# A change to a kernel

A Trainium2 kernel in raw Bass. Each change is traced through the code before it is run; then its result is given, and at the end why.

## The inputs

From the reference program:

~~~python
kernel_name = 'mk_early_fusion_d1_tok_img768_r4_8b5317'
~~~

The reference program's inputs, by name, type and shape:

~~~text
x: float32 [32, 3, 224, 224]
txt: float32 [32, 128, 192]
L0_tok_pl_w: float32 [192, 3, 16, 16]
L0_tok_pl_b: float32 [192]
L0_tok_pl_dw: float32 [192, 1, 3, 3]
L0_tok_pl_pw: float32 [192, 192, 1, 1]
L0_tok_pl_pwb: float32 [192]
L0_tok_pg_w1: float32 [192, 768, 1, 1]
L0_tok_pg_b1: float32 [192]
L0_tok_pg_dw: float32 [192, 1, 3, 3]
L0_tok_pg_pw: float32 [192, 192, 1, 1]
L0_tok_pg_pwb: float32 [192]
L0_tok_pg_w2: float32 [192, 192, 1, 1]
L0_tok_pg_b2: float32 [192]
L0_tok_alpha: float32 [1, 192, 1, 1]
L0_tok_f1_dw: float32 [192, 1, 3, 3]
L0_tok_f1_pw: float32 [192, 192, 1, 1]
L0_tok_f1_pwb: float32 [192]
L0_tok_f2_dw: float32 [192, 1, 3, 3]
L0_tok_f2_pw: float32 [192, 192, 1, 1]
L0_tok_f2_pwb: float32 [192]
L0_tok_f3_dw: float32 [192, 1, 3, 3]
L0_tok_f3_pw: float32 [192, 192, 1, 1]
L0_tok_f3_pwb: float32 [192]
L0_tok_ln_g: float32 [192]
L0_tok_ln_b: float32 [192]
L0_tok_cls: float32 [1, 1, 192]
L0_attn_qw1: float32 [192, 192]
L0_attn_qb1: float32 [192]
L0_attn_qw2: float32 [192, 192]
L0_attn_qb2: float32 [192]
L0_attn_kw1: float32 [192, 192]
L0_attn_kb1: float32 [192]
L0_attn_kw2: float32 [192, 192]
L0_attn_kb2: float32 [192]
L0_attn_vw1: float32 [192, 192]
L0_attn_vb1: float32 [192]
L0_attn_vw2: float32 [192, 192]
L0_attn_vb2: float32 [192]
L0_attn_ln_w: float32 [192]
L0_attn_ln_b: float32 [192]
L0_ffn_w_in: float32 [1024, 192]
L0_ffn_g_in: float32 [192]
L0_ffn_w_out: float32 [192, 512]
L0_ffn_g_out: float32 [512]
~~~

## The kernel

This version passes the check below. Parts that the changes do not touch are left out, as marked.

~~~python
# ... lines 1 to 6 stand in the diff
ALU = mybir.AluOpType
ACT = mybir.ActivationFunctionType
AXX = mybir.AxisListType.X
P = 128
D = 192
DB = D - P
IMAGES, SIDE, PATCH, CHANNELS = 32, 14, 16, 3
PAIRS = IMAGES // 2
N_PATCH = SIDE * SIDE
N_TXT = 128
T = 1 + N_PATCH + N_TXT
TILES = 3
ROWS = [P, P, T - 2 * P]
K_EMBED = CHANNELS * PATCH * PATCH
KC = K_EMBED // P
HID = 512
SPAN = 64
SEAM = P + SPAN - 1
LN_EPS, RMS_EPS, Q_EPS = 1e-5, 1e-6, 1e-5
# ... lines 26 to 30 left out
PW_ = SIDE + 2
PAD_A = (2 * SIDE + 3) * PW_
PAD_B = PW_ * PW_
ROWS_A = 2 * SIDE + 1
# ... lines 35 to 40 stand in the diff
COLS = 2 * len(VECTORS) + 2 * TAPS * len(DWS)
BROADS = ["f3_pwb", "ln_g", "ln_b", "vb2", "attn_ln_w", "attn_ln_b", "g_in"]
SQUARES = ["pl_pw", "pg_pw", "pg_w2", "f1_pw", "f2_pw", "qw1", "kw1", "vw1", "qw2", "kw2"]
# ... lines 44 to 47 left out
EMB_BB, EMB_GA, EMB_LA = range(3)
EMBS = 3
# ... lines 50 to 52 left out
PW_F1, PW_F2, PW_F3 = range(3)
PWS = 3
NT = 2 * TILES
# ... lines 56 to 62 stand in the diff
def last(pair):
    return pair == PAIRS - 1
def tiles_of(f):
    return NF + (f in LEFT)
def tile_no(f, n):
    return f * NF + sum(x < f for x in LEFT) + n
def last_tile(f):
    return f, tiles_of(f) - 1
def left_rows(f):
    return 2 * SPARE * (f - (LEFT[0] if f > LEFT[0] else -1))
def rows_of(f, n):
    return P if n < NF else left_rows(f)
def stores_of(f, n):
    return 1 if n not in (2, NF) else 2 if n == 2 else left_rows(f) // SPARE
TILE_LIST = [(f, n) for f in range(PAIRS) for n in range(tiles_of(f))]
def stores_before(g, parity):
    return 16 * sum(stores_of(*TILE_LIST[i]) for i in range(parity, g, 2))
def build(nc, xt, txt, cls, squares, f3w, v2w, plw, w1w, haar, cols, broads, gout, win, wout, mask,
          ident, out):
    ctx = ExitStack()
    with ctx:
        def sb(name, shape, dt=F32):
            return ctx.enter_context(nc.sbuf_tensor(name, shape, dt))
        def sem(name):
            return ctx.enter_context(nc.semaphore(name))
# ... lines 88 to 90 left out
        w_emb = sb("w_emb", [P, KC, EMBS, P])
# ... lines 92 to 96 left out
        c_gout = sb("c_gout", [P, HID])
# ... lines 98 to 101 left out
        w_in32 = sb("w_in32", [P, 2, 2 * HID])
        w_out32 = sb("w_out32", [P, 4, D])
        w_in = sb("w_in", [P, 2, 2 * HID], BF16)
        w_out = sb("w_out", [P, 4, D], BF16)
        c_mhalf = sb("c_mhalf", [P, NT])
        c_ones = sb("c_ones", [P, P])
        c_ws = sb("c_ws", [P, 10])
        x_sb = sb("x_sb", [P, KC, 2 * N_PATCH])
        padA = [sb(f"padA{i}", [P, PAD_A]) for i in range(3)]
        padB = [sb(f"padB{i}", [P, PAD_B]) for i in range(3)]
        accA = [sb(f"accA{i}", [P, ACC_A]) for i in range(2)]
        accB = [sb(f"accB{i}", [P, ACC_B]) for i in range(2)]
        prod = [early[:, :].rearrange("p (k n) -> p k n", k=TAPS), sb("prod", [P, TAPS, N_PATCH])]
        locA, locB = sb("locA", [P, 2 * N_PATCH]), sb("locB", [P, N_PATCH])
        mixA, mixB = sb("mixA", [P, 2 * N_PATCH]), sb("mixB", [P, N_PATCH])
# ... lines 117 to 123 stand in the diff
        xh = sb("xh", [P, TILES, 3 * P])
        xT = sb("xT", [P, 3, T])
        hq, hk, hv = sb("hq", [P, 3, T]), sb("hk", [P, 3, T]), sb("hv", [P, 3, T])
        q2 = sb("q2", [P, 4, T])
        k2 = sb("k2", [P, 3, T])
        v_sb = sb("v_sb", [P, TILES, 2, D])
        sc0 = sb("sc0", [P, 2, 2 * P])
        sc1 = sb("sc1", [P, 2, P + ROWS[2]])
# ... lines 132 to 146 stand in the diff
        xq = sb("xq", [P, 2, P], BF16)
        th = sb("th", [P, HID])
        ya = sb("ya", [P, HID])
        y_f = sb("y_f", [P, HID])
        sq_f = sb("sq_f", [P, HID])
        yg = sb("yg", [P, HID])
        r2 = sb("r2", [P, HID])
        yq = sb("yq", [P, 4, P], BF16)
        s2 = sb("s2", [P, 8])
        dq2 = [sb(f"dq2_{i}", [P, 1]) for i in range(2)]
        o_sb = [sb(f"o_sb{i}", [P, D]) for i in range(2)]
# ... lines 158 to 169 stand in the diff
        s_wq = sem("s_wq")
        s_fold = sem("s_fold")
        s_foldev = sem("s_foldev")
        x_loaded = sem("x_loaded")
        emb_full, emb_out = sem("emb_full"), sem("emb_out")
        e_tap, h_tap = sem("e_tap"), sem("h_tap")
        e_mul, h_mul = sem("e_mul"), sem("h_mul")
        e_sum, h_sum = sem("e_sum"), sem("h_sum")
        e_pw, h_pw = sem("e_pw"), sem("h_pw")
        g_act, glob_saved, loc_saved, f1_act = sem("g_act"), sem("glob_saved"), sem("loc_saved"), sem("f1_act")
        h_mixed, r_added = sem("h_mixed"), sem("r_added")
        z_step = sem("z_step")
        z_aff = sem("z_aff")
        tok_h, cls_put, txt_loaded = sem("tok_h"), sem("cls_put"), sem("txt_loaded")
        ln1 = sem("ln1")
        hb_done = sem("hb_done")
        stats_seen = sem("stats_seen")
        x_normed, y_normed, z_normed = sem("x_normed"), sem("y_normed"), sem("z_normed")
        at_full = sem("at_full")
        at_act = sem("at_act")
        v_ready, sc_masked = sem("v_ready"), sem("sc_masked")
        a6 = sem("a6")
        y_scaled, h2_ready = sem("y_scaled"), sem("h2_ready")
        f1s = sem("f1s")
        f_tr1, f_xq, f_in, f_th, f_y = sem("f_tr1"), sem("f_xq"), sem("f_in"), sem("f_th"), sem("f_y")
        f_ss, f_yg, f_s2, f_tr2, f_yq = sem("f_ss"), sem("f_yg"), sem("f_s2"), sem("f_tr2"), sem("f_yq")
        f_o, f_out = sem("f_o"), sem("f_out")
        rs_z, rs_1, rs_o, rs_f, rr_f, rr_h = (sem(x) for x in ("rs_z", "rs_1", "rs_o", "rs_f", "rr_f", "rr_h"))
        f_e = sem("f_e")
        r1_ready, r2_ready = sem("r1_ready"), sem("r2_ready")
        stored = [sem("stored0"), sem("stored1")]
        taken, joined = sem("taken"), sem("joined")
# ... lines 202 to 212 left out
        def inner_A(t, img):
            lo = (1 + img * (SIDE + 1)) * PW_
            return t[:, lo:lo + SIDE * PW_].rearrange("p (r c) -> p r c", c=PW_)[:, :, 1:1 + SIDE]
        def inner_B(t, lo=0, hi=P):
            return t[lo:hi, PW_:PW_ + SIDE * PW_].rearrange("p (r c) -> p r c", c=PW_)[:, :, 1:1 + SIDE]
        def grid(ap):
            return ap.rearrange("p (r c) -> p r c", c=SIDE)
        def tap_view(t, rows, k):
            lo = (k // 3) * PW_
            return t[:, lo:lo + rows * PW_].rearrange("p (r c) -> p r c", c=PW_)[:, :, k % 3:k % 3 + SIDE]
# ... lines 223 to 245 left out
        HALF = (slice(0, DB), slice(DB, P))
        ACC = {G_: 1, L_: 1, F1_: 0, F2_: 0, F3_: 0}
        EARLY = [(t_haar, haar), (w_glob, w1w), (c_col[:], cols),
                 (w_emb[:, :, EMB_LA, :], plw[:, :, 0:P]), (w_emb[:, :, EMB_BB, 0:DB], plw[:, :, P:D])]
        CONSTS = [(w_sq[:], squares), (w_in32[:], win), (w_out32[:], wout), (c_row[:], broads),
                  (w_f3[:], f3w), (w_v2[:], v2w), (c_gout[:], gout), (c_mask[:], mask), (c_id[:], ident)]
# ... lines 252 to 258 stand in the diff
        N_ZERO = len(FILL)
        def all_turns(turn):
            for it in range(PAIRS + DEPTH - 1):
# ... lines 262 to 264 left out
        def _(sp):
# ... lines 266 to 269 left out
            def store(f, n):
                at = tile_no(f, n) % 2
                sp.wait_ge(f_out, tile_no(f, n) + 1)
# ... lines 273 to 292 left out
            def load_txt(b):
# ... lines 294 to 296 left out
                for img in range(2):
                    sp.dma_start(h_sb[ROWS[2]:P, img * TILES + 1, :],
                                 txt[b * 2 + img, 0:P - ROWS[2], :]).then_inc(txt_loaded, 16)
                    sp.dma_start(h_sb[0:ROWS[2], img * TILES + 2, :],
                                 txt[b * 2 + img, P - ROWS[2]:N_TXT, :]).then_inc(txt_loaded, 16)
            def load_cls(b):
                sp.wait_ge(tok_h, (b + 1) * 2)
                for img in range(2):
                    sp.dma_start(h_sb[0:1, img * TILES, :], cls).then_inc(cls_put, 16)
# ... lines 306 to 324 left out
            for dst, src in EARLY:
                sp.dma_start(dst, src).then_inc(s_early, 16)
            load_x(0)
            for dst, src in CONSTS:
                sp.dma_start(dst, src).then_inc(s_cst, 16)
# ... lines 330 to 334 left out
        def _(pe):
# ... lines 336 to 352 left out
            def embed_chunk(pair, m, ks):
                if m == 0 and ks[0] == 0:
                    pe.wait_ge(x_loaded, pair * 16 + 16)
                if ks[0] == 0 and not (first(pair) and m == 0):
# ... lines 357 to 375 left out
            def mlp_wide(a, name, u0, src):
                w = w_sq[:, SQUARES.index(name)]
                dst = [pT[(u0 + c) % 2][:, 0:T] for c in range(2)]
# ... lines 379 to 383 left out
                for c in range(2):
                    mm(dst[c], w[HALF[c], B0A + c, :], src[HALF[c], 2, :], start=False, stop=True).then_inc(at_full, 1)
            def mlp_half(a, name, u0, src):
                w = w_sq[:, SQUARES.index(name)]
                dst = pT[(u0 + 2) % 2][:, 0:T]
# ... lines 389 to 391 left out
                mm(dst, w[:, BB, :], src[:, 2, :], start=False, stop=True).then_inc(at_full, 1)
# ... lines 393 to 400 left out
            def values(a, t):
# ... lines 402 to 405 left out
                for img in range(2):
                    dst = pT[(U_V2 + t) % 2][0:n, img * D:(img + 1) * D]
# ... lines 408 to 410 left out
            def scores(a, img):
# ... lines 412 to 415 left out
                for t, n in ((0, SEAM), (1, P + ROWS[2]), (2, ROWS[2])):
                    dst = pT[(U_SC + img) % 2][0:ROWS[t], at:at + n]
# ... lines 418 to 422 left out
            def mixed_values(a, i):
# ... lines 424 to 429 left out
                for j, (img, t) in enumerate(parts):
                    dst = pT[u % 2][0:ROWS[t], j * D:(j + 1) * D]
# ... lines 432 to 440 left out
            def rounded_token_transposes(f, n):
                m = rows_of(f, n)
                if n == 0 and first(f):
                    pe.wait_ge(s_wq, WQ_STEPS)
                pe.wait_ge(r1_ready, tile_no(f, n) + 1)
                if not (first(f) and n == 0):
                    pe.wait_ge(f_y, tile_no(f, n) * 2)
                if not (first(f) and n < 2):
                    pe.wait_ge(f_out, tile_no(f, n) - 1)
# ... lines 450 to 453 left out
            def ffn_in(f, n):
                m = rows_of(f, n)
                pe.wait_ge(f_xq, tile_no(f, n) + 1)
                if not (first(f) and n < 2):
                    pe.wait_ge(f_yq, tile_no(f, n) - 1)
# ... lines 459 to 463 left out
            def rounded_hidden_transposes(f, n):
                m = rows_of(f, n)
                pe.wait_ge(r2_ready, tile_no(f, n) + 1)
                if last(f) and n == NF:
                    pe.wait_ge(f_yq, tile_no(f, n))
                else:
                    pe.wait_ge(f_y, (tile_no(f, n) + 2) * 2)
# ... lines 471 to 474 left out
            def ffn_out(f, n):
                m = rows_of(f, n)
                pe.wait_ge(f_yq, tile_no(f, n) + 1)
                if not (first(f) and n == 0):
                    pe.wait_ge(f_out, tile_no(f, n))
# ... lines 480 to 513 left out
            def layer_F3(b, img):
# ... lines 515 to 518 left out
                for t, m in ((0, P), (1, ROWS[2])):
                    lo = t * P
                    dst = (pA, pB)[img][0:m, t * D:(t + 1) * D]
# ... lines 522 to 524 left out
            def weight_totals():
                pe.wait_ge(s_zero, N_ZERO)
                pe.wait_ge(s_abs, 3)
                mm(pGT[:, 0:3], c_ones[:, :], c_ws[:, 0:3], start=True, stop=True).then_inc(s_abs2, 1)
            def turn(it, par, on):
# ... lines 530 to 602 left out
                if on[0]:
                    embed_chunk(it, EMB_BB, range(0, 2))
# ... lines 605 to 611 left out
                if on[0]:
                    embed_chunk(it, EMB_BB, range(2, 4))
# ... lines 614 to 617 left out
                if on[0]:
                    embed_chunk(it, EMB_BB, range(4, 6))
# ... lines 620 to 644 left out
                if on[0]:
                    embed_chunk(it, EMB_GA, range(0, 2))
# ... lines 647 to 651 left out
                if on[1]:
                    layer_L(it - 1)
            pe.wait_ge(s_early, ALL_EARLY)
            n = 0
            for c in range(CHANNELS):
                for half in range(2):
                    dst = bank[n % 2]
                    if n >= 2:
                        pe.wait_ge(s_foldev, n - 1)
                    for k in range(2):
                        done = mm(dst[:, 0:D], t_haar[:, k, half * P:(half + 1) * P], w_glob[:, k, c, :],
                                  start=k == 0, stop=k == 1)
                    done.then_inc(s_fold, 1)
                    n += 1
            pe.wait_ge(s_foldev, KC)
            all_turns(turn)
        @block.scalar
        def _(act):
            go = nc.scalar.activation
            def embed_out(pair, m):
                act.wait_ge(emb_full, pair * EMBS + m + 1)
                if m == EMB_BB:
                    if not first(pair):
                        act.wait_ge(e_mul, pair * E_LAYERS * 2)
                    for img in range(2):
                        o = slice(img * DB, (img + 1) * DB)
                        go(inner_B(padB[0], o.start, o.stop), grid(img_cols(pE, img)[DB:P]), ACT.Gelu,
                           bias=colB("pg_b1", DB, P))
                        done = go(inner_B(padB[1], o.start, o.stop), grid(img_cols(pE, img)[0:DB]), ACT.Gelu,
                                  bias=colB("pl_b", 0, DB))
                else:
                    layer, name = (G_, "pg_b1") if m == EMB_GA else (L_, "pl_b")
                    if not first(pair):
                        act.wait_ge(e_tap, ((pair - 1) * E_LAYERS + layer + 1) * TAPS)
                    for img in range(2):
                        done = go(inner_A(padA[layer], img), grid(img_cols(pE, img)), ACT.Gelu, bias=colA(name))
# ... lines 688 to 690 left out
            def mlp_out(a, u0, dst, name, func, c):
                took(a, u0 + c)
                go(dst[:, c, :], pT[(u0 + c) % 2][:, 0:T], func,
                   bias=colA(name) if c < 2 else colB(name)).then_inc(at_act, 1)
            def transposed(a, t):
                took(a, U_XT + t)
                src = pT[(U_XT + t) % 2][:, 0:3 * P].rearrange("p (c n) -> p c n", c=3)
                go(xT[:, :, tok_cols(t)], src[:, :, 0:ROWS[t]], ACT.Copy).then_inc(at_act, 1)
            def queries_out(a, c):
                took(a, U_Q2 + c)
                src = pT[(U_Q2 + c) % 2]
                if c < 2:
                    done = go(q2[:, c, :], src[:, 0:T], ACT.Identity, bias=colA("qb2"))
                else:
                    go(q2[0:DB, 2, :], src[0:DB, 0:T], ACT.Identity, bias=colB("qb2", 0, DB))
                    done = go(q2[DB:P, 3, :], src[DB:P, 0:T], ACT.Identity, bias=colB("qb2", DB, P))
                done.then_inc(at_act, 1)
            def mixed_values_out(a, i):
# ... lines 709 to 716 left out
                go(y_sb[0:n, lo:hi + 1:hi - lo, :], src, ACT.Copy).then_inc(at_act, 1)
            def products(pair, s, ks):
                if ks[0] == 0:
# ... lines 720 to 733 left out
                for k in ks:
                    made = go(grid(prod[ACC[s] ^ 1][:, k, :]), tap_view(padB[min(s, 2)], SIDE, k), ACT.Copy,
                              scale=tapcol(s, 1, k))
                    if k in (3, TAPS - 1):
                        made.then_inc(muls, 1)
            def input_norm(a, t):
# ... lines 740 to 744 left out
                for n, at, lo, hi in ((t, 0, 0, D), (TILES + t, 2 * P, 0, P), (TILES + t, D, P, D)):
                    done = go(xh[0:m, t, at:at + hi - lo], h_sb[0:m, n, lo:hi], ACT.Identity,
                              bias=nm_a[0:m, n:n + 1], scale=rs_a[0:m, n:n + 1])
                done.then_inc(x_normed, 1)
            def output_norm(a, img):
                act.wait_ge(rs_o, a * 2 + 2)
                for n in range(img * TILES, (img + 1) * TILES):
                    m = ROWS[n % TILES]
                    done = go(y_sb[0:m, n, :], y_sb[0:m, n, :], ACT.Identity,
                              bias=nm_y[0:m, n:n + 1], scale=rs_y[0:m, n:n + 1])
                done.then_inc(y_normed, 1)
            def token_norm(it):
                act.wait_ge(rs_z, it * 2 + 2)
                for img, t, m in CELLS:
                    c = t * 2 + img
                    done = go(z_tok[0:m, t, img, :], z_tok[0:m, t, img, :], ACT.Identity,
                              bias=nm_tok[0:m, c:c + 1], scale=rs_tok[0:m, c:c + 1])
                done.then_inc(z_normed, 1)
            def round_tokens(f, par, n):
                if n == 0:
                    act.wait_ge(f1s, (f + 1) * F1_STEPS)
# ... lines 766 to 772 stand in the diff
                act.wait_ge(f_s2, (tile_no(f, n) + 1) * S2_STEPS)
                go(r2[0:m, :], yg[0:m, :], ACT.Copy, scale=s2[0:m, 6:7], bias=MAGIC_H).then_inc(r2_ready, 1)
            def rounded_hidden(f, n):
                m = rows_of(f, n)
                act.wait_ge(f_tr2, tile_no(f, n) + 1)
                if not (first(f) and n == 0):
                    act.wait_ge(f_o, tile_no(f, n))
                src = pUP16[:, 0:4 * P].rearrange("p (c n) -> p c n", c=4)
                go(yq[:, :, 0:m], src[:, :, 0:m], ACT.Copy, bias=-HALF_BIAS).then_inc(f_yq, 1)
            def rounded_tokens(f, n):
                m = rows_of(f, n)
                act.wait_ge(f_tr1, tile_no(f, n) + 1)
                src = pGT16[:, 0:2 * P].rearrange("p (c n) -> p c n", c=2)
                go(xq[:, :, 0:m], src[:, :, 0:m], ACT.Copy, bias=-HALF_BIAS).then_inc(f_xq, 1)
# ... lines 787 to 799 stand in the diff
                                                  (h2[0], w_out32[:].rearrange("p a b -> p (a b)")))):
                    go(scratch[:].rearrange("p a b -> p (a b)")[:, 0:w.shape[1]], w, ACT.Abs,
                       accum_out=c_ws[:, n:n + 1]).then_inc(s_abs, 1)
            def glob_out(it):
                base = it * 2 * PWS
                act.wait_ge(e_pw, base + 2 * PW_G + 1)
                go(g2A[:, :], pA[:, 0:2 * N_PATCH], ACT.Gelu, bias=colA("pg_pwb"))
                act.wait_ge(e_pw, base + 2 * PW_G + 2)
                go(g2B[:, :], pB[:, 0:N_PATCH], ACT.Gelu, bias=colB("pg_pwb")).then_inc(g_act, 1)
            def mix_out(it):
                if first(it):
                    act.wait_ge(s_gate, GATE_STEPS)
# ... lines 812 to 814 left out
                go(mixA[:, :], pA[:, 0:2 * N_PATCH], ACT.Identity, bias=c_gate[:, 6:7], scale=c_gate[:, 2:3])
                go(mixB[:, :], pB[:, 0:N_PATCH], ACT.Identity, bias=c_gate[:, 7:8],
                   scale=c_gate[:, 3:4]).then_inc(glob_saved, 1)
            def loc_out(it):
# ... lines 819 to 821 left out
                go(locA[:, :], pA[:, 0:2 * N_PATCH], ACT.Identity, bias=c_gate[:, 8:9])
                go(locB[:, :], pB[:, 0:N_PATCH], ACT.Identity, bias=c_gate[:, 9:10]).then_inc(loc_saved, 1)
            def f1_out(it):
                base = it * 2 * PWS
                act.wait_ge(h_pw, base + 2 * PW_F1 + 1)
                for img in range(2):
                    go(inner_A(padA[2], img), grid(img_cols(pA, img)), ACT.Relu, bias=colA("f1_pwb"))
                act.wait_ge(h_pw, base + 2 * PW_F1 + 2)
                go(inner_B(padB[2]), grid(pB[:, 0:N_PATCH]), ACT.Relu, bias=colB("f1_pwb")).then_inc(f1_act, 1)
            def turn(it, par, on):
# ... lines 832 to 884 left out
                if on[0]:
                    embed_out(it, EMB_BB)
# ... lines 887 to 990 left out
                if on[0]:
                    embed_out(it, EMB_GA)
# ... lines 993 to 1044 left out
            act.wait_ge(s_early, ALL_EARLY)
            act.wait_ge(s_zero, N_ZERO)
            i = 2 * VECTORS.index("alpha")
            go(c_gate[:, 0:2], c_col[:, i:i + 2], ACT.Tanh).then_inc(s_gate, 1)
            for n in range(KC):
                act.wait_ge(s_fold, n + 1)
                go(w_emb[:, n, EMB_GA, :], bank[n % 2][:, 0:P], ACT.Copy)
                go(w_emb[:, n, EMB_BB, DB:P], bank[n % 2][:, P:D], ACT.Copy).then_inc(s_foldev, 1)
            all_turns(turn)
        @block.vector
        def _(dve):
            v = nc.vector
            def hidden_round(j, f, n, par):
                m = rows_of(f, n)
                base = tile_no(f, n) * S2_STEPS
                ss, e, c2, mx, mm_, inv, qs = (s2[0:m, j:j + 1] for j in range(7))
                if j == 0:
                    dve.wait_ge(f_yg, tile_no(f, n) + 1)
                    if not (first(f) and n == 0):
                        dve.wait_ge(r2_ready, tile_no(f, n))
# ... lines 1065 to 1071 stand in the diff
                elif j == 3:
                    dve.wait_ge(f_s2, base + 3)
                    v.reciprocal(inv, mm_).then_inc(f_s2, 1)
                    v.tensor_scalar(dq2[tile_no(f, n) % 2][0:m, :], mm_, c_ws[0:m, 9:10], None, ALU.mult).then_inc(f_s2, 1)
                else:
                    dve.wait_ge(f_s2, base + 4)
                    v.tensor_scalar(qs, inv, 127.0, c2, ALU.mult, ALU.mult).then_inc(f_s2, 1)
            def taps(pair, s, *ks):
                tap, base = taps_at(pair, s)
                pad, acc = padA[min(s, 2)], accA[ACC[s]][:, 1:1 + ROWS_A * SIDE]
                run = pAcc[:, 0:ROWS_A * SIDE]
                for k in ks:
                    if k == 0:
# ... lines 1085 to 1103 left out
                        v.tensor_scalar(grid(run), tap_view(pad, ROWS_A, k), tapcol(s, 0, k), None,
                                        ALU.mult).then_inc(tap, 1)
                    else:
                        dve.wait_ge(tap, base + k)
# ... lines 1108 to 1113 left out
                        v.scalar_tensor_tensor(grid(acc if k == TAPS - 1 else run), tap_view(pad, ROWS_A, k),
                                               tapcol(s, 0, k), grid(run), ALU.mult, ALU.add).then_inc(tap, 1)
            def mix(it):
# ... lines 1117 to 1120 left out
                for img in range(2):
                    v.scalar_tensor_tensor(inner_A(padA[2], img), grid(img_cols(pA, img)), c_gate[:, 4:5],
                                           grid(img_cols(mixA, img)), ALU.mult, ALU.add)
                v.scalar_tensor_tensor(inner_B(padB[2]), grid(pB[:, 0:N_PATCH]), c_gate[:, 5:6], grid(mixB[:, :]),
                                       ALU.mult, ALU.add).then_inc(h_mixed, 1)
            def add_loc(it):
                dve.wait_ge(h_pw, it * 2 * PWS + 2 * PW_F2 + 2)
                for img in range(2):
                    v.scalar_tensor_tensor(inner_A(padA[2], img), grid(img_cols(pA, img)), c_gate[:, 10:11],
                                           grid(img_cols(locA, img)), ALU.max, ALU.add)
                v.scalar_tensor_tensor(inner_B(padB[2]), grid(pB[:, 0:N_PATCH]), c_gate[:, 11:12], grid(locB[:, :]),
                                       ALU.max, ALU.add).then_inc(r_added, 1)
            def token_biased(it, img):
# ... lines 1134 to 1136 left out
                for t, m in ((0, P), (1, ROWS[2])):
                    done = v.tensor_tensor(z_tok[0:m, t, img, :], (pA, pB)[img][0:m, t * D:(t + 1) * D],
                                           row("f3_pwb", m), ALU.add)
                if img == 1:
                    done.then_inc(z_step, 1)
            def token_stats(it):
# ... lines 1143 to 1148 left out
                for img, t, m in CELLS:
                    done = v.bn_aggr(mv_tok[0:m, t * 2 + img, :], st_tok[0:m, t * 2 + img, :])
                done.then_inc(z_step, 1)
                dve.wait_ge(z_step, it * 4 + 3)
                v.tensor_scalar(nm_tok[:, :], mv_tok[:, :, 0], -1.0, None, ALU.mult)
                v.tensor_scalar(rs_tok[:, :], mv_tok[:, :, 1], LN_EPS, None, ALU.add).then_inc(z_step, 1)
            def input_bn(a, tiles):
# ... lines 1156 to 1159 left out
                for n in tiles:
                    m = ROWS[n % TILES]
                    done = v.bn_stats(st_a[0:m, n, :], h_sb[0:m, n, :])
                if tiles[-1] == NT - 1:
                    done.then_inc(ln1, 1)
            def input_stats(a):
                dve.wait_ge(ln1, a * 3 + 1)
                dve.sem_inc(stats_seen, 1)
                for n in range(NT):
                    m = ROWS[n % TILES]
                    done = v.bn_aggr(mv_a[0:m, n, :], st_a[0:m, n, :])
                done.then_inc(ln1, 1)
                dve.wait_ge(ln1, a * 3 + 2)
                v.tensor_scalar(nm_a[:, :], mv_a[:, :, 0], -1.0, None, ALU.mult)
                v.tensor_scalar(rs_a[:, :], mv_a[:, :, 1], LN_EPS, None, ALU.add).then_inc(ln1, 1)
            def output_bn(a, i):
                u, parts = Y_UNITS[i]
                dve.wait_ge(at_act, a * ACT_UNITS + u - (UNITS - ACT_UNITS) + 1)
                for img, t in parts:
                    n, m = img * TILES + t, ROWS[t]
                    done = v.bn_stats(st_y[0:m, n, :], y_sb[0:m, n, :])
                if i == 2:
                    done.then_inc(a6, 1)
            def output_stats(a):
                dve.wait_ge(a6, a * 3 + 1)
                dve.sem_inc(stats_seen, 1)
                for n in range(NT):
                    m = ROWS[n % TILES]
                    done = v.bn_aggr(mv_y[0:m, n, :], st_y[0:m, n, :])
                done.then_inc(a6, 1)
                dve.wait_ge(a6, a * 3 + 2)
                v.tensor_scalar(nm_y[:, :], mv_y[:, :, 0], -1.0, None, ALU.mult)
                v.tensor_scalar(rs_y[:, :], mv_y[:, :, 1], LN_EPS, None, ALU.add).then_inc(a6, 1)
            def hidden_bn(f, par, tiles):
# ... lines 1194 to 1197 left out
                        dve.wait_ge(joined, (f + 1) * 16)
                    done = v.bn_stats(st_f[:, n, :], h2[par][:, n, :])
                if tiles[-1] == 2:
# ... lines 1201 to 1220 stand in the diff
                    tiles = range(tiles[0], NT)
                for n in tiles:
                    m = rows_of(f, n)
                    done = v.scalar_tensor_tensor(w_g[0:m, n, :], joint(f, par, n), mv_f[0:m, n, 0:1],
# ... lines 1225 to 1260 stand in the diff
                v.scalar_tensor_tensor(ya[0:m, :], th[0:m, :], 1.0, pGT[0:m, :], ALU.add,
                                       ALU.mult).then_inc(f_y, 1)
            def finished(f, n):
                m = rows_of(f, n)
                dve.wait_ge(f_o, tile_no(f, n) + 1)
                at = tile_no(f, n) % 2
                if not (first(f) and n < 2):
                    dve.wait_ge(stored[at], stores_before(tile_no(f, n), at))
                v.scalar_tensor_tensor(o_sb[at][0:m, :], pF[0:m, :], dq2[tile_no(f, n) % 2][0:m, :],
                                       joint(f, f % 2, n), ALU.mult, ALU.add).then_inc(f_out, 1)
            def lifted(f, n):
                m = rows_of(f, n)
                dve.wait_ge(f_y, tile_no(f, n) * 2 + 1)
                if not (first(f) and n == 0):
                    dve.wait_ge(f_yg, tile_no(f, n))
                    dve.wait_ge(f_ss, tile_no(f, n))
                v.tensor_tensor(y_f[0:m, :], ya[0:m, :], pUP[0:m, :], ALU.mult).then_inc(f_y, 1)
            def values_out(a, t):
# ... lines 1279 to 1281 left out
                v.tensor_tensor(v_sb[0:m, t, :, :], src, wide(row("vb2", m), 2), ALU.add).then_inc(v_ready, 1)
            def scores_out(a, img):
# ... lines 1284 to 1286 left out
                v.tensor_tensor(sc0[:, img, 0:SEAM], src[:, 0:SEAM], c_mask[:, 0:SEAM], ALU.mult)
                v.tensor_tensor(sc1[:, img, :], src[:, SEAM:SEAM + n1], c_mask[:, 0:n1], ALU.mult)
                v.tensor_tensor(sc2[0:n2, img, :], src[0:n2, SEAM + n1:SEAM + n1 + n2], c_mask[0:n2, 0:n2],
                                ALU.mult).then_inc(sc_masked, 1)
            def ternary_weights():
                dve.wait_ge(s_abs2, 1)
                steps = [0]
                def wdone(ins):
                    steps[0] += 1
                    ins.then_inc(s_wq, 1)
                    dve.wait_ge(s_wq, steps[0])
                wdone(v.tensor_copy(c_ws[:, 0:3], pGT[:, 0:3]))
                wdone(v.tensor_copy(c_id16[:, :], c_id[:, :]))
                wdone(v.tensor_tensor(c_ws[:, 3:4], c_ws[:, 0:1], c_ws[:, 1:2], ALU.add))
                wdone(v.tensor_scalar(c_ws[:, 4:5], c_ws[:, 3:4], 1.0 / (2 * HID * D), Q_EPS, ALU.mult, ALU.max))
                wdone(v.tensor_scalar(c_ws[:, 5:6], c_ws[:, 2:3], 1.0 / (HID * D), Q_EPS, ALU.mult, ALU.max))
# ... lines 1303 to 1308 stand in the diff
                    wdone(v.tensor_scalar(w16[:], w32[:], -1.0, None, ALU.max))
                assert steps[0] == WQ_STEPS
            def turn(it, par, on):
# ... lines 1312 to 1358 left out
                if on[4]:
                    hidden_bn(it - 4, par, (4, 2))
                if on[5]:
# ... lines 1362 to 1368 stand in the diff
                    taps(it - 1, L_, 6)
                if on[5]:
                    hidden_round(3, it - 5, 3, odd)
# ... lines 1372 to 1391 left out
                if on[1]:
                    if first(it - 1):
                        ternary_weights()
# ... lines 1395 to 1405 stand in the diff
                    hidden_round(3, it - 5, 4, odd)
                    if it - 5 in LEFT:
# ... lines 1408 to 1412 left out
                    if it - 5 in LEFT:
                        lifted(it - 5, 5)
# ... lines 1415 to 1421 stand in the diff
                if on[5]:
                    if it - 5 in LEFT:
# ... lines 1424 to 1533 left out
                if on[3]:
                    output_stats(it - 3)
# ... lines 1536 to 1541 stand in the diff
                gsteps[0] += 1
                ins.then_inc(s_gate, 1)
                dve.wait_ge(s_gate, gsteps[0])
            dve.wait_ge(s_gate, 1)
            gdone(v.tensor_scalar(c_gate[:, 2:4], c_gate[:, 0:2], 1.0, 0.5, ALU.add, ALU.mult))
            gdone(v.tensor_scalar(c_gate[:, 4:6], c_gate[:, 2:4], -1.0, 1.0, ALU.mult, ALU.add))
            gdone(v.tensor_tensor(c_gate[:, 6:8], c_gate[:, 4:6], c_col[:, pb_:pb_ + 2], ALU.mult))
            gdone(v.tensor_tensor(c_gate[:, 12:14], c_gate[:, 2:4], c_col[:, b2:b2 + 2], ALU.mult))
            gdone(v.tensor_tensor(c_gate[:, 6:8], c_gate[:, 6:8], c_gate[:, 12:14], ALU.add))
            gdone(v.tensor_tensor(c_gate[:, 8:10], c_col[:, pb_:pb_ + 2], c_col[:, f2b:f2b + 2], ALU.add))
            gdone(v.tensor_scalar(c_gate[:, 10:12], c_col[:, f2b:f2b + 2], -1.0, None, ALU.mult))
            assert gsteps[0] == GATE_STEPS
            all_turns(turn)
        @block.gpsimd
        def _(pool):
            g = nc.gpsimd
            def root(ap):
                m, n = ap.shape
                return g.tensor_tensor(ap, ap, c_mhalf[0:m, 0:n], ALU.pow)
            def hidden_scale(f, n):
                m = rows_of(f, n)
                pool.wait_ge(f_y, (tile_no(f, n) + 1) * 2)
                if not (first(f) and n == 0):
# ... lines 1565 to 1572 stand in the diff
                pr = prod[ACC[s] ^ 1]
                if j == 0:
                    pool.wait_ge(muls, made + 1)
                    g.tensor_tensor(pr[:, 0:2, :], pr[:, 0:2, :], pr[:, 2:4, :], ALU.add).then_inc(added, 1)
                elif j == 1:
                    pool.wait_ge(muls, made + 2)
                    g.tensor_tensor(pr[:, 4:6, :], pr[:, 4:6, :], pr[:, 6:8, :], ALU.add).then_inc(added, 1)
                elif j == 2:
                    pool.wait_ge(added, base + 2)
                    g.tensor_tensor(pr[:, 0:2, :], pr[:, 0:2, :], pr[:, 4:6, :], ALU.add).then_inc(added, 1)
                elif j == 3:
                    pool.wait_ge(added, base + 3)
                    g.tensor_tensor(pr[:, 0, :], pr[:, 0, :], pr[:, 1, :], ALU.add).then_inc(added, 1)
                else:
# ... lines 1587 to 1592 left out
                    pool.wait_ge(added, base + 4)
                    g.tensor_tensor(accB[ACC[s]][:, 1:1 + N_PATCH], pr[:, 0, :], pr[:, TAPS - 1, :],
                                    ALU.add).then_inc(added, 1)
            def center(rs, nm, at, after):
                root(rs[:, :]).then_inc(after, 1)
                pool.wait_ge(after, at)
                g.tensor_tensor(nm[:, :], nm[:, :], rs[:, :], ALU.mult).then_inc(after, 1)
# ... lines 1600 to 1605 left out
            def output_gain(f):
                pool.wait_ge(y_normed, (f + 1) * 2)
                g.tensor_tensor(y_sb[:, :, :], y_sb[:, :, :], wide(row("attn_ln_w"), NT),
                                ALU.mult).then_inc(y_scaled, 1)
            def output_add(f, par):
                pool.wait_ge(y_scaled, f + 1)
                if not first(f) and not first(f - 1):
                    pool.wait_ge(f_out, tile_no(f - 1, 0))
                    pool.wait_ge(joined, (f - 1) * 16)
                g.tensor_tensor(h2[par][:, :, :], y_sb[:, :, :], hb_sb[:, :, :],
                                ALU.add).then_inc(h2_ready, 1)
            def biased_tokens(c):
# ... lines 1618 to 1621 left out
                    pool.wait_ge(h2_ready, c)
                g.tensor_tensor(hb_sb[:, :, :], h_sb[:, :, :], wide(row("attn_ln_b"), NT),
                                ALU.add).then_inc(hb_done, 1)
# ... lines 1625 to 1636 stand in the diff
                pool.wait_ge(z_normed, b + 1)
                m = (P, ROWS[2])[t]
                g.tensor_tensor(z_tok[0:m, t, :, :], z_tok[0:m, t, :, :], wide(row("ln_g", m), 2),
                                ALU.mult).then_inc(z_aff, 1)
            def token_add(b, t):
# ... lines 1642 to 1646 left out
                g.tensor_tensor(h_sb[0:m, t:t + TILES + 1:TILES, :], z_tok[0:m, t, :, :],
                                wide(row("ln_b", m), 2), ALU.add).then_inc(tok_h, 1)
            def turn(it, par, on):
# ... lines 1650 to 1678 left out
                    sum_products(it - 2, F2_, 2)
                    sum_products(it - 2, F2_, 3)
                    sum_products(it - 2, F2_, 4)
# ... lines 1682 to 1693 stand in the diff
                    if it - 5 in LEFT:
                        hidden_root(it - 5, 5)
                    if it - 5 in LEFT:
# ... lines 1697 to 1732 left out
            for ap, value in FILL:
                g.memset(ap, value).then_inc(s_zero, 1)
            all_turns(turn)
def kernel(**inputs):
    import numpy as np
    import concourse.bacc as bacc
    from concourse.bass_utils import run_bass_kernel_spmd
# ... lines 1740 to 1745 left out
    def pair_blocks(w):
        o = np.zeros((P, 6, P), np.float32)
        o[:, AA] = w[:P, :P]
        o[:DB, B0A] = w[P:, :P]
        o[DB:, B1A] = w[P:, :P]
        o[:, AB0, :DB] = w[:P, P:]
        o[:, AB1, DB:] = w[:P, P:]
        o[:DB, BB, :DB] = w[P:, P:]
        o[DB:, BB, DB:] = w[P:, P:]
        return o
    def token_blocks(w):
        o = np.zeros((P, 3, D), np.float32)
        o[:, 0] = w[:P]
        o[:DB, 1] = w[P:]
        o[DB:, 2] = w[P:]
        return o
    x = a["x"].reshape(PAIRS, 2, CHANNELS, SIDE, PATCH, SIDE, PATCH).transpose(0, 2, 4, 6, 1, 3, 5)
# ... lines 1763 to 1810 left out
~~~

## The check

Each version is built for the chip and then run in the instruction-level simulator with its race detector on. The run must end, and the outputs must be finite and agree with the reference within bounds. A version can fail by a data race, a semaphore race, a deadlock, NaN or inf, wrong values, a read of memory that it has not written, or a refusal by the build. The simulator fills memory that was never written with NaN and refuses most reads of bytes that still belong to an earlier tile.

## Change 1, to the kernel above

~~~diff
--- before.py
+++ after.py
@@ -1,6 +1,7 @@
 import concourse.bass as bass
 from concourse import mybir
 from contextlib import ExitStack
+import math
 F32 = mybir.dt.float32
 BF16 = mybir.dt.bfloat16
 F16 = mybir.dt.float16
@@ -35,6 +36,7 @@
 IMG1 = (SIDE + 1) * SIDE
 ACC_A = 1 + ROWS_A * SIDE
 ACC_B = 1 + N_PATCH
+OWN = 68
 VECTORS = ["pl_b", "pl_pwb", "pg_b1", "pg_pwb", "pg_b2", "alpha", "f1_pwb", "f2_pwb",
            "qb1", "kb1", "vb1", "qb2", "kb2"]
 DWS = ["pg_dw", "pl_dw", "f1_dw", "f2_dw", "f3_dw"]
@@ -56,7 +58,7 @@
 NF = NT - 1
 SPARE = ROWS[2] - SPAN
 LEFT = (11, PAIRS - 1)
-F1_STEPS, S2_STEPS, WQ_STEPS, GATE_STEPS = 16, 6, 14, 8
+F1_STEPS, S2_STEPS, WQ_STEPS, GATE_STEPS = 10, 6, 15, 8
 DEPTH = 7
 def first(pair):
     return pair == 0
@@ -117,7 +119,6 @@
         g2A, g2B = sb("g2A", [P, 2 * N_PATCH]), sb("g2B", [P, N_PATCH])
         z_tok = sb("z_tok", [P, 2, 2, D])
         st_tok = sb("st_tok", [P, 4, 6])
-        mv_tok = sb("mv_tok", [P, 4, 2])
         rs_tok, nm_tok = sb("rs_tok", [P, 4]), sb("nm_tok", [P, 4])
         h_sb = sb("h_sb", [P, NT, D])
         hb_sb = sb("hb_sb", [P, NT, D])
@@ -132,15 +133,13 @@
         sc2 = sb("sc2", [P, 2, ROWS[2]])
         y_sb = sb("y_sb", [P, NT, D])
         st_a = sb("st_a", [P, NT, 6])
-        mv_a = sb("mv_a", [P, NT, 2])
         rs_a, nm_a = sb("rs_a", [P, NT]), sb("nm_a", [P, NT])
         st_y = sb("st_y", [P, NT, 6])
-        mv_y = sb("mv_y", [P, NT, 2])
         rs_y, nm_y = sb("rs_y", [P, NT]), sb("nm_y", [P, NT])
         h2 = [sb(f"h2_{i}", [P, NT, D]) for i in range(2)]
         st_f = sb("st_f", [P, NT, 6])
         mv_f = sb("mv_f", [P, NT, 2])
-        sm = [sb(f"sm{i}", [P, 12, NT]) for i in range(2)]
+        sm = [sb(f"sm{i}", [P, 4, NT]) for i in range(2)]
         left = [sb(f"left{i}", [P, D]) for i in range(2)]
         w_g = sb("w_g", [P, NT, D])
         r1 = sb("r1", [P, NT, 2 * P])
@@ -158,12 +157,17 @@
         bank = [ctx.enter_context(nc.psum_tensor(f"bank{i}", [P, 512], F32)) for i in range(8)]
         pAcc, pA, pB, pE = bank[0], bank[1], bank[2], bank[3]
         pT = [bank[4], bank[5]]
+        own = pAcc[:, ROWS_A * SIDE:ROWS_A * SIDE + OWN]
+        mv_a, mv_y = (own[:, i * 2 * NT:(i + 1) * 2 * NT].rearrange("p (n s) -> p n s", s=2) for i in range(2))
+        mv_tok = own[:, 4 * NT:4 * NT + 8].rearrange("p (n s) -> p n s", s=2)
+        mx_f, t_f, mm_f, inv_f = (own[:, 4 * NT + 8 + i * NT:4 * NT + 8 + (i + 1) * NT] for i in range(4))
         pUP, pGT = bank[6], bank[7]
         pUP16, pGT16 = pUP[:, :].bitcast(F16), pGT[:, :].bitcast(F16)
         pF = pGT[:, 2 * P:2 * P + D]
         s_early = sem("s_early")
         s_cst = sem("s_cst")
         s_zero = sem("s_zero")
+        s_own = sem("s_own")
         s_gate = sem("s_gate")
         s_abs = sem("s_abs")
         s_abs2 = sem("s_abs2")
@@ -252,7 +256,7 @@
         ALL_EARLY, ALL_CONSTS = 16 * len(EARLY), 16 * len(CONSTS)
         Y_UNITS = ((U_Y, ((0, 0), (0, 1))), (U_Y + 1, ((0, 2), (1, 2))), (U_Y + 2, ((1, 0), (1, 1))))
         CELLS = [(img, t, (P, ROWS[2])[t]) for img in range(2) for t in range(2)]
-        FILL = [(t[:], 0.0) for t in (*padA, *padB, *sm, h_sb, y_sb, v_sb, sc2, mv_tok, mv_a, mv_y, mv_f, w_g)]
+        FILL = [(t[:], 0.0) for t in (*padA, *padB, *sm, h_sb, y_sb, v_sb, sc2, mv_f, w_g)]
         FILL += [(t[:, 0:1], 0.0) for t in (*accA, *accB)]
         FILL += [(c_mhalf[:], -0.5)]
         FILL += [(q2[:, 2:4, :], 0.0), (sc0[:, :, SEAM:2 * P], 0.0), (r1[:, :, D:2 * P], MAGIC_H), (c_ones[:], 1.0)]
@@ -766,7 +770,7 @@
                     if not first(f):
                         act.wait_ge(f_tr1, tile_no(f, 0))
                 m = rows_of(f, n)
-                go(r1[0:m, n, 0:D], w_g[0:m, n, :], ACT.Copy, scale=sm[par][0:m, 8, n:n + 1],
+                go(r1[0:m, n, 0:D], w_g[0:m, n, :], ACT.Copy, scale=sm[par][0:m, 1, n:n + 1],
                    bias=MAGIC_H).then_inc(r1_ready, 1)
             def round_hidden(f, n):
                 m = rows_of(f, n)
@@ -787,13 +791,12 @@
             def gate_tanh(f, n, par):
                 m = rows_of(f, n)
                 act.wait_ge(f_in, tile_no(f, n) + 1)
-                go(th[0:m, :], pGT[0:m, :], ACT.Tanh, scale=sm[par][0:m, 9, n:n + 1]).then_inc(f_th, 1)
+                go(th[0:m, :], pGT[0:m, :], ACT.Tanh, scale=sm[par][0:m, 2, n:n + 1]).then_inc(f_th, 1)
             def mean_square(f, n, par):
                 m = rows_of(f, n)
                 act.wait_ge(f_y, (tile_no(f, n) + 1) * 2)
-                go(sq_f[0:m, :], y_f[0:m, :], ACT.Square, accum_out=s2[0:m, 0:1]).then_inc(f_ss, 1)
-                act.wait_ge(f_ss, tile_no(f, n) + 1)
-                go(s2[0:m, 1:2], s2[0:m, 0:1], ACT.Copy, scale=sm[par][0:m, 11, n:n + 1], bias=RMS_EPS).then_inc(f_e, 1)
+                go(sq_f[0:m, :], y_f[0:m, :], ACT.Square, scale=sm[par][0:m, 3, n:n + 1],
+                   accum_out=s2[0:m, 0:1]).then_inc(f_ss, 1)
             def weight_sums():
                 act.wait_ge(s_cst, ALL_CONSTS)
                 for n, (scratch, w) in enumerate(((hb_sb, w_in32[:, 0, :]), (w_g, w_in32[:, 1, :]),
@@ -1065,7 +1068,7 @@
                     v.tensor_reduce(mx, yg[0:m, :], AXX, ALU.max, apply_absolute_value=True).then_inc(f_s2, 1)
                 elif j == 1:
                     dve.wait_ge(rr_h, tile_no(f, n) + 1)
-                    v.tensor_scalar(c2, e, sm[par][0:m, 10, n:n + 1], None, ALU.mult).then_inc(f_s2, 1)
+                    v.tensor_scalar(c2, e, sm[par][0:m, 3, n:n + 1], math.sqrt(HID), ALU.mult, ALU.mult).then_inc(f_s2, 1)
                 elif j == 2:
                     dve.wait_ge(f_s2, base + 2)
                     v.tensor_scalar(mm_, mx, c2, Q_EPS, ALU.mult, ALU.max).then_inc(f_s2, 1)
@@ -1201,20 +1204,19 @@
                     if f in LEFT:
                         done = v.bn_stats(st_f[0:left_rows(f), NF, :], joint(f, par, NF))
                     done.then_inc(f1s, 1)
-            def token_scale_0(f, par):
+            def token_scale_0(f):
                 base = f * F1_STEPS
-                rs = sm[par][:, 0, :]
                 dve.wait_ge(f1s, base + 1)
                 dve.sem_inc(stats_seen, 1)
+                if not first(f):
+                    dve.wait_ge(rs_f, f)
                 for n in range(tiles_of(f)):
                     m = rows_of(f, n)
                     done = v.bn_aggr(mv_f[0:m, n, :], st_f[0:m, n, :])
                 done.then_inc(f1s, 1)
-                dve.wait_ge(f1s, base + 2)
-                v.tensor_scalar(rs, mv_f[:, :, 1], LN_EPS, None, ALU.add).then_inc(f1s, 1)
             def token_gain(f, par, tiles):
                 if tiles[0] == 0:
-                    dve.wait_ge(f1s, f * F1_STEPS + 3)
+                    dve.wait_ge(f1s, f * F1_STEPS + 2)
                     if not first(f):
                         dve.wait_ge(r1_ready, tile_no(f, 0))
                 if tiles[-1] == NF - 1 and f in LEFT:
@@ -1225,36 +1227,27 @@
                                                   row("g_in", m), ALU.subtract, ALU.mult)
                 if tiles[-1] >= NF - 1:
                     done.then_inc(f1s, 1)
-            def token_scale_1(f, par):
+            def token_scale_1(f):
                 base = f * F1_STEPS
-                mx = sm[par][:, 5, :]
-                dve.wait_ge(f1s, base + 4)
-                v.tensor_reduce(mx[:, 0:tiles_of(f)], w_g[:, 0:tiles_of(f), :], AXX, ALU.max, apply_absolute_value=True).then_inc(f1s, 1)
+                dve.wait_ge(f1s, base + 3)
+                n = tiles_of(f)
+                v.tensor_reduce(mx_f[:, 0:n], w_g[:, 0:n, :], AXX, ALU.max, apply_absolute_value=True).then_inc(f1s, 1)
             def token_scale_2(f, par):
-                base = f * F1_STEPS
-                rs, t1, ms, rr = (sm[par][:, j, :] for j in range(4))
-                dve.wait_ge(rs_f, f + 1)
-                v.tensor_tensor(t1, mv_f[:, :, 1], rs, ALU.mult).then_inc(f1s, 1)
-                dve.wait_ge(f1s, base + 6)
-                v.tensor_tensor(ms, t1, rs, ALU.mult).then_inc(f1s, 1)
-                dve.wait_ge(f1s, base + 7)
-                v.tensor_scalar(rr, ms, RMS_EPS, None, ALU.add).then_inc(f1s, 1)
-            def token_scale_3(f, par):
-                rs, t1, ms, rr, c1, mx, mm_, inv, qs, hd, kk, ks = (sm[par][:, j, :] for j in range(12))
-                count = [f * F1_STEPS + 8]
+                c1, qs, hd, kk = (sm[par][:, j, :] for j in range(4))
+                count = [f * F1_STEPS + 4]
                 def done(ins):
                     count[0] = count[0] + 1
                     ins.then_inc(f1s, 1)
                     dve.wait_ge(f1s, count[0])
                 dve.wait_ge(rr_f, f + 1)
-                done(v.tensor_tensor(c1, rs, rr, ALU.mult))
-                done(v.tensor_tensor(t1, mx, c1, ALU.mult))
-                done(v.tensor_scalar(mm_, t1, Q_EPS, None, ALU.max))
-                done(v.reciprocal(inv, mm_))
-                done(v.tensor_scalar(hd, mm_, c_ws[:, 8:9], None, ALU.mult))
-                done(v.scalar_tensor_tensor(kk, hd, 2.0, hd, ALU.mult, ALU.mult))
-                done(v.scalar_tensor_tensor(ks, kk, 1.0 / HID, kk, ALU.mult, ALU.mult))
-                v.scalar_tensor_tensor(qs, inv, 127.0, c1, ALU.mult, ALU.mult).then_inc(f1s, 1)
+                dve.wait_ge(f1s, count[0])
+                done(v.tensor_tensor(t_f, mx_f, c1, ALU.mult))
+                done(v.tensor_scalar(mm_f, t_f, Q_EPS, None, ALU.max))
+                done(v.reciprocal(inv_f, mm_f))
+                v.tensor_scalar(hd, mm_f, c_ws[:, 8:9], None, ALU.mult).then_inc(f1s, 1)
+                count[0] = count[0] + 1
+                done(v.scalar_tensor_tensor(qs, inv_f, 127.0, c1, ALU.mult, ALU.mult))
+                v.scalar_tensor_tensor(kk, hd, c_ws[:, 3:4], mm_f, ALU.mult, ALU.mult).then_inc(f1s, 1)
             def gated(f, n):
                 m = rows_of(f, n)
                 dve.wait_ge(f_th, tile_no(f, n) + 1)
@@ -1303,6 +1296,7 @@
                 wdone(v.reciprocal(c_ws[:, 6:8], c_ws[:, 4:6]))
                 wdone(v.tensor_scalar(c_ws[:, 8:9], c_ws[:, 4:5], 1.0 / 254.0, None, ALU.mult))
                 wdone(v.tensor_scalar(c_ws[:, 9:10], c_ws[:, 5:6], 1.0 / 127.0, None, ALU.mult))
+                wdone(v.tensor_scalar(c_ws[:, 3:4], c_ws[:, 8:9], 2.0 / math.sqrt(HID), None, ALU.mult))
                 for w32, w16, sc in ((w_in32, w_in, 6), (w_out32, w_out, 7)):
                     wdone(v.tensor_scalar(w32[:], w32[:], c_ws[:, sc:sc + 1], MAGIC, ALU.mult, ALU.add))
                     wdone(v.tensor_scalar(w32[:], w32[:], MAGIC, 1.0, ALU.subtract, ALU.min))
@@ -1362,7 +1356,7 @@
                     hidden_round(0, it - 5, 3, odd)
                     hidden_round(1, it - 5, 3, odd)
                 if on[4]:
-                    token_scale_0(it - 4, par)
+                    token_scale_0(it - 4)
                 if on[5]:
                     hidden_round(2, it - 5, 3, odd)
                 if on[1]:
@@ -1395,11 +1389,9 @@
                 if on[5]:
                     hidden_round(1, it - 5, 4, odd)
                 if on[4]:
-                    token_scale_1(it - 4, par)
+                    token_scale_1(it - 4)
                 if on[5]:
                     hidden_round(2, it - 5, 4, odd)
-                if on[4]:
-                    token_scale_2(it - 4, par)
                 if on[2]:
                     taps(it - 2, F3_, 1)
                 if on[5]:
@@ -1415,7 +1407,7 @@
                 if on[2]:
                     taps(it - 2, F3_, 3)
                 if on[4]:
-                    token_scale_3(it - 4, par)
+                    token_scale_2(it - 4, par)
                 if on[2]:
                     taps(it - 2, F3_, 4)
                     taps(it - 2, F3_, 5)
@@ -1536,6 +1528,8 @@
                 if on[0]:
                     taps(it, G_, 6)
             dve.wait_ge(s_zero, N_ZERO)
+            v.memset(own, 0.0).then_inc(s_own, 1)
+            dve.wait_ge(s_own, 1)
             al, pb_, b2, f2b = (2 * VECTORS.index(x) for x in ("alpha", "pl_pwb", "pg_b2", "f2_pwb"))
             gsteps = [1]
             def gdone(ins):
@@ -1565,8 +1559,11 @@
                     pool.wait_ge(r2_ready, tile_no(f, n))
                 g.tensor_tensor(yg[0:m, :], y_f[0:m, :], c_gout[0:m, :], ALU.mult).then_inc(f_yg, 1)
             def hidden_root(f, n):
+                m = rows_of(f, n)
+                pool.wait_ge(f_ss, tile_no(f, n) + 1)
+                g.tensor_scalar(s2[0:m, 1:2], s2[0:m, 0:1], RMS_EPS, None, ALU.add).then_inc(f_e, 1)
                 pool.wait_ge(f_e, tile_no(f, n) + 1)
-                root(s2[0:rows_of(f, n), 1:2]).then_inc(rr_h, 1)
+                root(s2[0:m, 1:2]).then_inc(rr_h, 1)
             def sum_products(pair, s, j):
                 muls, made = muls_at(pair, s)
                 added, base = sums_at(pair, s)
@@ -1625,12 +1622,14 @@
             def token_center(b):
                 pool.wait_ge(z_step, (b + 1) * 4)
                 center(rs_tok, nm_tok, b * 2 + 1, rs_z)
-            def first_root(f, par):
-                pool.wait_ge(f1s, f * F1_STEPS + 3)
-                root(sm[par][:, 0, :]).then_inc(rs_f, 1)
-            def second_root(f, par):
-                pool.wait_ge(f1s, f * F1_STEPS + 8)
-                root(sm[par][:, 3, :]).then_inc(rr_f, 1)
+            def token_root(f, par):
+                pool.wait_ge(f1s, f * F1_STEPS + 2)
+                if not first(f) and not first(f - 1):
+                    pool.wait_ge(f1s, (f - 1) * F1_STEPS)
+                c1 = sm[par][:, 0, :]
+                g.tensor_scalar(c1, mv_f[:, :, 1], 1.0 + RMS_EPS, RMS_EPS * LN_EPS, ALU.mult, ALU.add).then_inc(rs_f, 1)
+                pool.wait_ge(rs_f, f + 1)
+                root(c1).then_inc(rr_f, 1)
             def token_gain(b, t):
                 if first(b):
                     pool.wait_ge(s_cst, ALL_CONSTS)
@@ -1682,12 +1681,10 @@
                 if on[3]:
                     biased_tokens(it - 3)
                 if on[4]:
-                    first_root(it - 4, par)
+                    token_root(it - 4, par)
                 if on[5]:
                     hidden_scale(it - 5, 4)
                     hidden_root(it - 5, 4)
-                if on[4]:
-                    second_root(it - 4, par)
                 if on[2]:
                     sum_products(it - 2, F3_, 0)
                 if on[5]:
~~~

### Trace

1. Hunks in order.
- `import math`; `OWN = 68`.
- `F1_STEPS` 16→10, `WQ_STEPS` 14→15.
- SBUF `mv_tok`, `mv_a`, `mv_y` removed; `sm` becomes [P,4,NT].
- `own` in bank 0 (`pAcc`) holds `mv_a`, `mv_y`, `mv_tok`, `mx_f`, `t_f`, `mm_f`, `inv_f`; new `s_own`.
- `FILL` loses three entries.
- ACT scales move to `sm` rows 1, 2, 3; the ACT copy incrementing `f_e` is removed.
- `hidden_round` j=1 uses row 3 and sqrt(HID).
- `token_scale_0` gains an `rs_f` wait, loses the `rs` write; `token_gain` waits base+2; `token_scale_1` writes `mx_f`; scales 2 and 3 merge.
- `ternary_weights` rewrites `c_ws[:, 3:4]`.
- DVE call sites; `v.memset(own, 0.0)`.
- Pool `hidden_root` adds the epsilon; `token_root` replaces both roots.

2. Bounds. ROWS_A = 29, so `run` is columns 0:406 and `own` 406:474, below 512. NT = 6: `mv_a` 0:12, `mv_y` 12:24, `mv_tok` 24:32, then 32:38, 38:44, 44:50, 50:56, all under 68. Byte offset 1624 is fp32-aligned; all writes are fp32.

3. Does another engine touch bank 0? The Trainium skill, PSUM — Partial Sum Buffer, says two engines on one bank × quadrant collide even on disjoint columns, that a matmul's first flag clears bits and not data, and that a VectorE instruction takes at most one PSUM tensor input. The fold uses `bank[n % 2]`: PE writes `dst[:, 0:D]` of bank 0 for n = 0, 2, 4, and ACT copies from `bank[0][:, 0:P]` and `[:, P:D]`. The new memset stands after `dve.wait_ge(s_zero, N_ZERO)` only. PE's fold waits `s_early` (and `s_foldev` for n ≥ 2), ACT waits `s_early`, `s_zero`, `s_fold`. Neither waits `s_own`.
Reverse order: DVE waits `s_gate >= 1` after the memset, not before. ACT is released by the same `s_zero` value, issues the Tanh, then copies from bank 0 once `s_fold >= 1`. No chain runs from `s_own` to PE or ACT before the fold, and none from `s_fold` or `s_foldev` to the memset: `s_zero` comes only from Pool memsets. All these prologue lines are printed. So the DVE write to bank 0, all 128 partitions, is unordered against PE's matmul into bank 0 and ACT's reads of it. The old first DVE access to `pAcc` was in `taps`, downstream of embedding, which follows `pe.wait_ge(s_foldev, KC)`. This is a bank conflict on every build.

4. Later bank-0 use. `mv_a`, `mv_y`, `mv_tok` are written by DVE `bn_aggr` and read by DVE `tensor_scalar`; Pool `center` reads only SBUF (`rs_*`, `nm_*`, `c_mhalf`); `mv_f`, which Pool now reads, stays in SBUF. `mx_f`…`inv_f` are DVE only. These first accesses come at turn 2 or later, long after the fold. Single engine, no collision.

5. PSUM operand count: `tensor_tensor(t_f, mx_f, c1)` one; `scalar_tensor_tensor(qs, inv_f, 127.0, c1)` one; `scalar_tensor_tensor(kk, hd, c_ws, mm_f)` one; `tensor_scalar(mm_f, t_f)` and `reciprocal(inv_f, mm_f)` one. Legal. Memset to PSUM is on DVE, not Pool.

6. `f1s` count per f: `hidden_bn` 1, `bn_aggr` 2, `token_gain` 3, reduce 4, t_f 5, mm_f 6, inv_f 7, hd 8, qs 9, kk 10. Matches `F1_STEPS = 10`. Waits: base+1, +2, +3, +4 line up. `hd` has no immediate wait; count goes to 8, `done(qs)` waits 9, which covers `hd` before `kk` reads it. f = 0: `round_tokens` waits 10; f = 15 waits 160.

7. `WQ_STEPS`: 5 + 3 + 1 + 2·3 = 15. `c_ws[:, 3:4]` was last read by the `c_ws[:, 4:5]` step, which `wdone` has waited for. `kk` reads it on DVE after `ternary_weights` in turn 1.

8. First reads. `mx_f[:, 0:n]` has n = 5 for f not in LEFT; column 5 is read by `t_f` and until f = 11 is zero from the memset, ordered by `dve.wait_ge(s_own, 1)`. Rows above `ROWS[2]` = 69 of `mv_a` likewise read zeros. `c1` in column 5 until f = 11: var 0 gives (1e-11)^-0.5 ≈ 3.2e5, finite; `mm_f` = Q_EPS, `inv_f` = 1e5. The matmul flags clear no data, so the zeros survive.

9. `token_root`. Reads `mv_f` after `f1s >= base+2`. The next `bn_aggr` at f+1 waits `rs_f >= f+1`, incremented by that read: closed. It overwrites `c1` of `sm[par]`, last read at f−2 by `qs`; the wait `(f-1)*10` is f−2's full count. One `rs_f` and one `rr_f` increment per f; DVE waits `rr_f >= f+1`. No cycle: Pool's call sits where `first_root` did and needs less.

10. Rows `qs`, `hd`, `kk` rewritten at f+2: `token_gain` waits `r1_ready` for earlier tiles, and these rows were written in the same function before; DVE's `finished` of f's tiles precedes in its stream, the exact position being in left-out lines.

11. `s2`. ACT's `accum_out` into `s2[:,0]` for tile g+1 against Pool's read for g: ACT waits `f_y >= 2(g+2)`, from `lifted(g+1)`, which waits `f_yg >= g+1` and `f_ss >= g+1`; neither covers Pool's add where `hidden_scale(g)` precedes `hidden_root(g)`. If `hidden_round(1, g)`, waiting `rr_h >= g+1`, precedes `lifted(g+1)` on DVE, it closes; that order is left out. Pool's write of `e` for g+1 against DVE's read for g: where `hidden_scale(g+1)` precedes `hidden_root(g+1)`, it waits `r2_ready >= g+1`, which follows `f_s2` complete for g. Closed there.

12. Values. Old c1 = rs·(var·rs² + ε)^-0.5 = (var + ε(var + LN_EPS))^-0.5, equal to the new form. Old kk = 2hd², ks = kk²/HID, e = ss·ks + ε. New kk = hd·mm·2·c8/√HID = 2hd²/√HID; Square with that scale sums to ss·4hd⁴/HID; `c2` = e·kk·√HID restores 2hd². Equivalent.

13. Weighing. Counts, operands and arithmetic agree. The memset of `own` in bank 0 is unordered with the fold's PE writes and ACT reads of that bank, in the prologue, ahead of any other doubt. The forecast is a PSUM bank conflict reported as a data race.

Verdict before the run: it fails with a data race (chance of passing: 17 in 100).

### Result

The version failed with a data race.

~~~text
PsumBankConflict: PSUM bank conflict (core 0): DVE WRITE(bank0) and the earlier PE WRITE(bank0) both use PSUM bank 0, partitions 0-31, and nothing orders them: the earlier instruction is PE instruction #2 and engine DVE is only synchronized with PE instructions through #0.
Prior Instruction I-536 :  PE Matmult out=[dt.float32@bank0_set:[[512, 128], [1, 192]]] in=[dt.float32@early_set+576:[[1764, 128], [1, 192]], dt.float32@early_set+1408:[[1764, 128], [1, 128]]] start_tensor_calc=False stop_tensor_calc=True tile_size=(128, 128) tile_position=(0, 0)  update:S[s_fold]++1
Current Instruction I-9049 : DVE Memset wait:S[s_zero]>=23 out=[dt.float32@bank0_set+406:[[512, 128], [1, 68]]] mode=Const constant=0  update:S[s_own]++1
~~~

## Trying a fix

Step 3 of the trace found it: I-9049 is the memset of `own`, columns 406:474 of bank 0, waiting only `s_zero` >= 23; I-536 is the fold's matmul that increments `s_fold`. A wait on `s_foldev` >= `KC` before the memset covers every fold matmul and ScalarE copy.

~~~diff
--- before.py
+++ after.py
@@ -1529,4 +1529,5 @@
                     taps(it, G_, 6)
             dve.wait_ge(s_zero, N_ZERO)
+            dve.wait_ge(s_foldev, KC)
             v.memset(own, 0.0).then_inc(s_own, 1)
             dve.wait_ge(s_own, 1)
~~~

The sixth `s_foldev` increment follows all ScalarE copies, each of which waited for its `s_fold` count, so both engines are finished with bank 0. The fold needs no VectorE increment, and ScalarE issues its Tanh first, so no cycle arises. No total changes. The remaining doubt is a hidden fault: the order around `s2` in left-out turns, or another bank 0 access there; the printed calls make both unlikely. Chance of passing: 83 in 100.

The patched version passed the check.

The run confirms the wait: with it alone added, the check passed; the patched version was not run on a chip. The patch cures the fault and keeps the whole change. It gives up the overlap of the fold with the memset and the gate steps that follow it. `pe.wait_ge(s_own, 1)` before the fold would also give an order. The forecast's "make both unlikely" is a guess at left-out lines; the pass does not prove it for a chip.

## Why change 1 failed

The Trainium skill, PSUM — Partial Sum Buffer, gives the deciding rule: two engines on one bank × quadrant collide even at disjoint columns. In the passing kernel the same fold stood, but no DVE write to bank 0 ran in the prologue. The first printed one was in `taps`, likely ordered behind `pe.wait_ge(s_foldev, KC)`.

On a chip, an overlap in time would raise a collision error and mostly drop the DVE write (not run).

The trace in hindsight. Step 3 decided it, and step 13 rightly put it ahead of the other doubts.

Steps 10 and 11 rested on left-out DVE order, as did step 3's claim about the old first `taps` access. The patched version keeps `mean_square`, `hidden_root` and `token_scale_2` as changed, so the checker accepts the `s2[0:m, 0:1]` order doubted in step 11. That pass settles nothing about the chip.

To carry over. When a change places new data in the spare columns of a PSUM bank, list every engine that touches that bank in the same 32-partition quadrants, prologue uses under another name such as `bank[n % 2]` included, and find a semaphore chain, in one direction or the other, between each such use on another engine and each new access; disjoint columns do not separate two engines.
